# A change to a kernel

A Trainium2 kernel in Tile for eight cores. Each change is traced through the code before it is run; then its result is given, and at the end why.

## The inputs

From the reference program:

~~~python
kernel_name = 'mk_prb_d2_jaxref_r8_dec247'
~~~

The reference program's inputs, by name, type and shape, before any split over the cores:

~~~text
L0_attn_hidden_states: bfloat16 [1, 2048, 256]
L0_attn_w_qkv: bfloat16 [768, 256]
L0_attn_w_o: bfloat16 [256, 256]
L0_ffn_Wg: bfloat16 [16, 256]
L0_ffn_balance_bias: bfloat16 [16]
L0_ffn_W1: bfloat16 [16, 256, 128]
L0_ffn_W2: bfloat16 [16, 128, 256]
L1_attn_W: bfloat16 [256, 768]
L1_attn_b: bfloat16 [768]
L1_ffn_w_router: bfloat16 [256, 16]
L1_ffn_we1: bfloat16 [16, 256, 128]
L1_ffn_we3: bfloat16 [16, 256, 128]
L1_ffn_we2: bfloat16 [16, 128, 256]
L1_ffn_ws1: bfloat16 [256, 512]
L1_ffn_ws3: bfloat16 [256, 512]
L1_ffn_ws2: bfloat16 [512, 256]
~~~

## The kernel

This version passes the check below.

~~~python
import numpy as np
from contextlib import ExitStack
import concourse.bass as bass
import concourse.tile as tile
from concourse import mybir
BF = mybir.dt.bfloat16
F32 = mybir.dt.float32
ACT = mybir.ActivationFunctionType
ALU = mybir.AluOpType
AX = mybir.AxisListType
RG = [list(range(8))]
def input_shard_spec():
    return {}
def kernel(tc, ins, outs):
    with ExitStack() as es:
        es.enter_context(tc.manual_schedule(engines={mybir.EngineType.PE, mybir.EngineType.SP}))
        body(tc, tc.nc, ins, outs, es)
def body(tc, nc, ins, outs, es):
    V, S, G, T, SY = nc.vector, nc.scalar, nc.gpsimd, nc.tensor, nc.sync
    x = ins["L0_attn_hidden_states"]
    out = outs[0]
    const = es.enter_context(tc.tile_pool(name="const", bufs=1))
    big = es.enter_context(tc.tile_pool(name="big", bufs=1))
    work = es.enter_context(tc.tile_pool(name="work", bufs=3))
    ps = es.enter_context(tc.tile_pool(name="ps", bufs=2, space=bass.MemoryType.PSUM))
    dram = es.enter_context(tc.tile_pool(name="dram", bufs=1, space=bass.MemoryType.DRAM))
    pid = SY.partition_id()
    wqn = big.tile([128, 6, 256], BF, name="wqn")
    S.dma_start(out=wqn[:], in_=ins["L0_attn_w_qkv"].rearrange("(b p) h -> p b h", p=128))
    cst = np.zeros((128, 136), np.float32)
    cst[:, 0:128] = np.eye(128)
    for h in range(8):
        cst[:, 128 + h] = 0.25 * ((np.arange(128) // 16) == h)
    cstt = nc.inline_tensor(cst)
    cf = const.tile([128, 136], F32, name="cf")
    S.dma_start(out=cf[:], in_=cstt[:, :])
    x_own = big.tile([128, 2, 256], BF, name="x_own")
    xo = x[0].rearrange("(t q c) d -> q t c d", t=2, c=8)
    SY.dma_start(out=x_own[:], in_=xo[:, :, bass.ds(pid, 1), :].rearrange("q t c d -> q t (c d)"))
    tri = np.zeros((8, 128, 16), np.float32)
    kp = np.arange(128)[:, None]
    qq = np.arange(16)[None, :]
    for c in range(8):
        tri[c] = (8 * (kp % 16) + kp // 16 <= 8 * qq + c)
    maskf = const.tile([128, 16], F32, name="maskf")
    trit = nc.inline_tensor(tri)
    wgn = big.tile([16, 256], BF, name="wgn")
    SY.dma_start(out=wgn[:], in_=ins["L0_ffn_Wg"][:, :])
    bal = const.tile([128, 16], BF, name="bal")
    SY.dma_start(out=bal[:], in_=ins["L0_ffn_balance_bias"].rearrange("(o e) -> o e", o=1).broadcast_to([128, 16]))
    SY.dma_start(out=maskf[:], in_=trit[bass.ds(pid, 1), :, :].rearrange("c p q -> (c p) q"))
    w1 = big.tile([128, 16, 2, 128], BF, name="w1")
    for i in range(2):
        e8 = slice(8 * i, 8 * i + 8)
        SY.dma_start(out=w1[:, e8, :, :], in_=ins["L0_ffn_W1"][e8].rearrange("e (p c) h -> p e c h", c=2))
    start_order = ExitStack()
    start_order.enter_context(tc.manual_schedule(engines={mybir.EngineType.DVE, mybir.EngineType.Activation}))
    S.preload_act_table(ACT.Exp)
    ident = const.tile([128, 128], BF, name="ident")
    hmask = const.tile([128, 8], F32, name="hmask")
    mask = const.tile([128, 16], BF, name="mask")
    nhalf = const.tile([128, 4], F32, name="nhalf")
    zer = const.tile([128, 512], BF, name="zer")
    ones = const.tile([128, 128], BF, name="ones")
    bp = big.tile([128, 768], BF, name="bp")
    VO = big.tile([128, 2, 16, 17], BF, name="VO")
    V.memset(nhalf[:], -0.5)
    V.memset(zer[:], 0.0)
    V.memset(ones[:], 1.0)
    V.memset(VO[:, :, :, 16:17], 1.0)
    PD = [big.tile([128, 8, 128], BF, name=f"PD{k}") for k in range(8)]
    for k in range(1, 8):
        V.memset(PD[k][:, :, 0:16 * k], 0.0)
    G.memset(bp[:], 0.0)
    V.tensor_copy(ident[:], cf[:, 0:128])
    V.tensor_copy(hmask[:], cf[:, 128:136])
    hmb = const.tile([128, 8], BF, name="hmb")
    V.tensor_copy(hmb[:], cf[:, 128:136])
    def ln_stats(src, st, mv, ve, i):
        V.bn_stats(st[:, i, :], src[:, i, :])
        V.bn_aggr(mv[:, i, :], st[:, i, :])
        V.tensor_scalar(ve[:, i:i + 1], mv[:, i, 1:2], 1e-5, None, ALU.add)
    st = work.tile([128, 2, 6], F32, name="st", tag="st")
    mv = work.tile([128, 2, 2], F32, name="mv", tag="mv")
    rs = work.tile([128, 2], F32, name="rs", tag="rs")
    ve = work.tile([128, 2], F32, name="ve", tag="ve")
    xno = big.tile([128, 2, 256], BF, name="xno")
    xnoT = big.tile([128, 2, 2, 128], BF, name="xnoT")
    def transp(src, dst, t):
        pt = ps.tile([128, 2, 128], BF, name="pt", tag="m")
        for c in range(2):
            T.transpose(pt[:, c, :], src[:, t, c:256:2], ident[:])
        V.tensor_copy(dst[:, t, :, :], pt[:])
    wqT = big.tile([128, 2, 768], BF, name="wqT")
    def wprep(i):
        pw = ps.tile([128, 2, 256], BF, name="pw", tag="s")
        for c in range(2):
            for b in range(2):
                T.transpose(pw[:, c, 128 * b:128 * b + 128], wqn[:, 2 * i + b, c:256:2], ident[:])
        S.copy(wqT[:, :, 256 * i:256 * i + 256], pw[:])
    KO = big.tile([128, 2, 2, 128], BF, name="KO")
    KTg = [big.tile([128, 8, 256], BF, name=f"KTg{t}") for t in range(2)]
    KT = [big.tile([128, 2, 8, 128], BF, name=f"KT{t}") for t in range(2)]
    VA = [big.tile([128, 8, 272], BF, name=f"VA{t}") for t in range(2)]
    QT = big.tile([128, 2, 256], BF, name="QT")
    Qbd = big.tile([128, 2, 2, 8, 128], BF, name="Qbd")
    O = [None, None]
    def warm(n):
        for i in range(n):
            T.matmul(O[0][:].rearrange("p h e -> p (h e)"), zer[:, 0:128], zer[:, 0:272], start=False, stop=False, skip_group_check=True)
    def ozero(t):
        O[t] = ps.tile([128, 16, 17], F32, name=f"O{t}", tag="acc")
        T.matmul(O[t][:].rearrange("p h e -> p (h e)"), zer[:, 0:128], zer[:, 0:272], start=True, stop=False, skip_group_check=True)
    ozero(0)
    warm(13)
    wprep(1)
    wprep(2)
    wprep(0)
    wg0 = big.tile([128, 2, 16], BF, name="wg0")
    pg = ps.tile([128, 32], BF, name="pg", tag="m")
    for c in range(2):
        T.transpose(pg[:, 16 * c:16 * c + 16], wgn[:, c:256:2], ident[0:16, 0:16])
    for t in range(2):
        V.bn_stats(st[:, t, :], x_own[:, t, :])
    for t in range(2):
        V.bn_aggr(mv[:, t, :], st[:, t, :])
    V.tensor_scalar(ve[:], mv[:, :, 1], 1e-5, None, ALU.add)
    V.tensor_copy(mask[:], maskf[:])
    G.tensor_tensor(rs[:], ve[:], nhalf[:, 0:2], ALU.pow)
    for t in range(2):
        V.tensor_scalar(xno[:, t, :], x_own[:, t, :], mv[:, t, 0:1], rs[:, t:t + 1], ALU.subtract, ALU.mult)
    for t in range(2):
        transp(xno, xnoT, t)
        warm(1)
    V.tensor_copy(wg0[:], pg[:].rearrange("p (c e) -> p c e", c=2))
    hold = {}
    def router(xT, w, topk, l0, ts, nm):
        nt = len(ts)
        pl = ps.tile([128, nt, 16], F32, name="pl", tag="m")
        for i, t in enumerate(ts):
            for c in range(2):
                T.matmul(pl[:, i, :], xT[:, t, c, :], w[:, c, :], start=(c == 0), stop=(c == 1))
        sc = work.tile([128, nt, 24], F32, name=f"sc{nm}", tag="sc")
        sr = work.tile([128, nt, 24], F32, name=f"sr{nm}", tag="sr")
        m8 = work.tile([128, nt, 8], F32, name=f"m8{nm}", tag="m8")
        cw = work.tile([128, nt, 16], BF, name=f"cw{nm}", tag="cw")
        sm = work.tile([128, nt], F32, name=f"sm{nm}", tag="sm")
        V.memset(sc[:, :, 16:24], -1.0)
        if l0:
            zt = work.tile([128, nt, 16], F32, name=f"zt{nm}", tag="zt")
            V.tensor_tensor(zt[:], pl[:], bal[:].unsqueeze(1).broadcast_to([128, nt, 16]), ALU.add)
            V.tensor_scalar(zt[:], zt[:], -80.0, None, ALU.max)
            S.activation(zt[:], zt[:], ACT.Exp, scale=-1.0)
            hold["zt"] = zt
        else:
            mx = work.tile([128, nt], F32, name=f"mx{nm}", tag="mx")
            V.tensor_reduce(mx[:], pl[:], axis=AX.X, op=ALU.max, negate=True)
            for i in range(nt):
                S.activation(sc[:, i, 0:16], pl[:, i, :], ACT.Exp, bias=mx[:, i:i + 1])
        return lambda: router_b(topk, l0, nt, sc, sr, m8, cw, sm)
    def router_b(topk, l0, nt, sc, sr, m8, cw, sm):
        if l0:
            zt = hold["zt"]
            V.tensor_scalar(zt[:], zt[:], 1.0, None, ALU.add)
            V.reciprocal(sc[:, :, 0:16], zt[:])
        for i in range(nt):
            V.max(m8[:, i, :], sc[:, i, :])
        V.memset(m8[:, :, topk:8], -1.0)
        for i in range(nt):
            V.match_replace(sr[:, i, :], m8[:, i, :], sc[:, i, :], 0.0)
        V.tensor_tensor(sr[:, :, 0:16], sc[:, :, 0:16], sr[:, :, 0:16], ALU.subtract)
        V.tensor_reduce(sm[:], sr[:, :, 0:16], axis=AX.X, op=ALU.add)
        if l0:
            V.tensor_scalar(sm[:], sm[:], 1e-6, 2.0, ALU.add, ALU.mult)
        else:
            V.tensor_scalar(sm[:], sm[:], 1.25, None, ALU.mult)
        V.reciprocal(sm[:], sm[:])
        for i in range(nt):
            V.tensor_scalar(cw[:, i, :], sr[:, i, 0:16], sm[:, i:i + 1], None, ALU.mult)
        return cw
    def qproj(t):
        pq = ps.tile([128, 2, 128], F32, name="pq", tag="s")
        for b in range(2):
            for c in range(2):
                T.matmul(pq[:, b, :], wqT[:, c, 128 * b:128 * b + 128], xnoT[:, t, c, :], start=(c == 0), stop=(c == 1))
        S.copy(QT[:, :, 128 * t:128 * t + 128], pq[:])
    def qbd1(t, b, h, eng):
        src, dst = QT[:, b, 128 * t:128 * t + 128], Qbd[:, t, b, h, :]
        if eng is S:
            S.activation(dst, src, ACT.Copy, scale=hmask[:, h:h + 1])
        else:
            eng.tensor_scalar(dst, src, hmask[:, h:h + 1], None, ALU.mult)
    def krear(t, b):
        return V.tensor_copy(KT[t][:, b, :, :].rearrange("p k (r l) -> p k r l", l=16), KTg[t][:].rearrange("p r (b k l) -> p b k r l", b=2, l=16)[:, b, :, :, :])
    with tc.collective(replica_groups=RG, shared_outs=[KTg[0][:], VA[0][:], KTg[1][:], VA[1][:]], sems=4) as cc:
        for t in range(2):
            pk = ps.tile([128, 2, 128], F32, name="pk", tag="m")
            for b in range(2):
                for c in range(2):
                    T.matmul(pk[:, b, :], wqT[:, c, 256 + 128 * b:384 + 128 * b], xnoT[:, t, c, :], start=(c == 0), stop=(c == 1))
            S.copy(KO[:, t, :, :], pk[:])
            cc.remote_dma_broadcast_einops(KTg[t][:], KO[:, t, :, :].rearrange("p b q -> p (b q)"), remote_sem=cc.sems[2 * t], repeat="R p f -> S p R f")
            pv = ps.tile([128, 256], F32, name="pv", tag="m")
            for c in range(2):
                T.matmul(pv[:], xnoT[:, t, c, :], wqT[:, c, 512:768], start=(c == 0), stop=(c == 1))
            (V.tensor_copy if t == 0 else S.copy)(VO[:, t, :, 0:16], pv[:].rearrange("p (h e) -> p h e", h=16))
            cc.remote_dma_broadcast_einops(VA[t][:], VO[:, t, :, :].rearrange("p h e -> p (h e)"), remote_sem=cc.sems[2 * t + 1], repeat="R (k l) f -> S (R l) k f", sizes={"k": 8, "l": 16})
            qproj(t)
            if t == 0:
                for h in range(8):
                    qbd1(0, 0, h, V if h < 5 else S)
        for t in range(2):
            cc.wait_inc(cc.sems[2 * t], 16, acquire=[KTg[t][:]])
            cc.wait_inc(cc.sems[2 * t + 1], 16, acquire=[VA[t][:]])
    hold["rt0"] = router(xnoT, wg0, 2, True, [0, 1], "0")
    k00 = krear(0, 0)
    start_order.close()
    es.enter_context(tc.issue_after(k00.ins))
    for b in range(2):
        G.tensor_tensor(Qbd[:, 1, b, :, :], QT[:, b, 128:256].unsqueeze(1).broadcast_to([128, 8, 128]),
                        hmb[:].unsqueeze(2).broadcast_to([128, 8, 128]), ALU.mult)
    h0 = big.tile([128, 16, 256], BF, name="h0")
    hs0 = h0
    def l0_up(e2):
        ph = ps.tile([128, 2, 256], F32, name="ph", tag="m")
        for u in range(2):
            for c in range(2):
                T.matmul(ph[:, u, :].rearrange("p (t q) -> p t q", t=2), w1[:, 2 * e2 + u, c, :], xnoT[:, :, c, :], start=(c == 0), stop=(c == 1))
        th = work.tile([128, 2, 256], BF, name="th", tag="th", bufs=2)
        S.activation(th[:], ph[:], ACT.Tanh, scale=0.5)
        V.scalar_tensor_tensor(h0[:, 2 * e2:2 * e2 + 2, :], th[:], 1.0, ph[:], ALU.add, ALU.mult)
    won = big.tile([128, 2, 256], BF, name="won")
    w2 = big.tile([128, 16, 256], BF, name="w2")
    wr = big.tile([128, 2, 16], BF, name="wr")
    wL1 = big.tile([128, 2, 768], BF, name="wL1")
    ws1 = big.tile([128, 2, 512], BF, name="ws1")
    ws3 = big.tile([128, 2, 512], BF, name="ws3")
    ws2 = big.tile([128, 4, 256], BF, name="ws2")
    we1 = big.tile([128, 16, 2, 128], BF, name="we1")
    we3 = big.tile([128, 16, 2, 128], BF, name="we3")
    we2 = big.tile([128, 16, 256], BF, name="we2")
    def late1():
        first_late = SY.dma_start(out=won[:], in_=ins["L0_attn_w_o"].rearrange("(b p) h -> p b h", p=128))
        tc.add_manual_dep(first_late.ins, cc.last_trigger.ins.name, mybir.DependencyInfo(mybir.DependencyClass.Sync, mybir.DependencyReason.DATA), reason="load order")
    def late1b():
        SY.dma_start(out=w2[:], in_=ins["L0_ffn_W2"].rearrange("e h d -> h e d"))
    def late2():
        SY.dma_start(out=wr[:], in_=ins["L1_ffn_w_router"].rearrange("(p c) e -> p c e", c=2))
        SY.dma_start(out=bp[0:1, :], in_=ins["L1_attn_b"].rearrange("(o e) -> o e", o=1))
    def late2b():
        SY.dma_start(out=wL1[:], in_=ins["L1_attn_W"].rearrange("(p c) o -> p c o", c=2))
    def late3():
        SY.dma_start(out=ws1[:], in_=ins["L1_ffn_ws1"].rearrange("(p c) o -> p c o", c=2))
        SY.dma_start(out=ws3[:], in_=ins["L1_ffn_ws3"].rearrange("(p c) o -> p c o", c=2))
        SY.dma_start(out=ws2[:], in_=ins["L1_ffn_ws2"].rearrange("(c p) o -> p c o", p=128))
        for i in range(2):
            e8 = slice(8 * i, 8 * i + 8)
            SY.dma_start(out=we1[:, e8, :, :], in_=ins["L1_ffn_we1"][e8].rearrange("e (p c) h -> p e c h", c=2))
            SY.dma_start(out=we3[:, e8, :, :], in_=ins["L1_ffn_we3"][e8].rearrange("e (p c) h -> p e c h", c=2))
        SY.dma_start(out=we2[:], in_=ins["L1_ffn_we2"].rearrange("e h d -> h e d"))
    def bounce1(cw, nt, nm):
        pc = ps.tile([16, nt, 128], BF, name="pc", tag="m")
        for i in range(nt):
            T.transpose(pc[:, i, :], cw[:, i, :], ident[:])
        cwT = work.tile([16, nt, 128], BF, name=f"cwT{nm}", tag="cwT")
        V.tensor_copy(cwT[:], pc[:])
        cd = dram.tile([16, nt * 128], BF, name=f"cd{nm}")
        SY.dma_start(out=cd[:], in_=cwT[:].rearrange("p a b -> p (a b)"))
        return cd
    def bounce2(cd, nt, nm):
        cwb = big.tile([128, 16, nt * 128], BF, name=f"cwb{nm}")
        SY.dma_start(out=cwb[:], in_=cd[:].unsqueeze(0).broadcast_to([128, 16, nt * 128]))
        return cwb
    def unit(t, b, kt, last):
        kh, kk = kt // 8, kt % 8
        diag = kh == t
        q0 = 16 * kk if diag else 0
        n = 128 - q0
        sp = ps.tile([128, 2, 4, 128], F32, name="sp", tag="s")
        spv = sp[:].rearrange("p a h q -> p a (h q)")[:, :, 0:4 * n].rearrange("p a (h q) -> p a h q", h=4)
        for hv in range(2):
            T.matmul(spv[:, hv, :, :], KT[kh][:, b, kk, :], Qbd[:, t, b, 4 * hv:4 * hv + 4, q0:128], start=True, stop=True)
        if diag:
            P = PD[kk]
        else:
            P = work.tile([128, 8, 128], BF, name="P", tag="P", bufs=4)
        S.activation(P[:, :, q0:128].rearrange("p (a h) q -> p a h q", a=2), spv, ACT.Exp)
        if diag:
            pm = P[:, :, q0:q0 + 16]
            V.tensor_tensor(pm, pm, mask[:].unsqueeze(1).broadcast_to([128, 8, 16]), ALU.mult)
        def pv():
            for h in range(8):
                T.matmul(O[t][:, 8 * b + h, :], P[:, h, :], VA[kh][:, kk, 17 * (8 * b + h):17 * (8 * b + h) + 17], start=False, stop=last, skip_group_check=True)
        return pv
    KS = [[0, 7, 1, 6, 2, 5, 3, 4], [0, 15, 1, 14, 2, 13, 3, 12, 4, 11, 5, 10, 6, 9, 7, 8]]
    units = [(t, b, k) for t in range(2) for b in range(2) for k in KS[t]]
    hooks = {i: [] for i in range(-1, 48)}
    def attention():
        pend = []
        for i, (t, b, k) in enumerate(units):
            nx = unit(t, b, k, k == KS[t][-1])
            for f in hooks[i]:
                f()
            if len(pend) == 2:
                pend.pop(0)()
            pend.append(nx)
        for f in pend:
            f()
    woT = big.tile([128, 2, 256], BF, name="woT")
    def wo_prep():
        pw = ps.tile([128, 2, 256], BF, name="pw2", tag="m")
        for c in range(2):
            for b in range(2):
                T.transpose(pw[:, c, 128 * b:128 * b + 128], won[:, b, 128 * c:128 * c + 128], ident[:])
        V.tensor_copy(woT[:], pw[:])
    def hs(t, i):
        (V if t == 0 else G).tensor_tensor(hs0[:, 4 * i:4 * i + 4, 128 * t:128 * t + 128], h0[:, 4 * i:4 * i + 4, 128 * t:128 * t + 128],
                                           hold["cwb0"][:, 4 * i:4 * i + 4, 128 * t:128 * t + 128], ALU.mult)
    x1 = [big.tile([128, 1, 256], F32, name=f"x1_{t}") for t in range(2)]
    xn1T = big.tile([128, 2, 2, 128], BF, name="xn1T")
    qkvb = big.tile([128, 2, 6, 128], BF, name="qkvb")
    stat = big.tile([128, 2, 6], F32, name="stat")
    def yz_init():
        hold["yz"] = ps.tile([128, 2, 256], F32, name="yz", tag="acc")
        hold["y", 0], hold["y", 1] = hold["yz"][:, 0, :], hold["yz"][:, 1, :]
        T.matmul(hold["yz"][:].rearrange("p a b -> p (a b)"), zer[:, 0:128], zer[:], start=True, stop=False, skip_group_check=True)
    def y_moe(t, es):
        for e in es:
            T.matmul(hold["y", t], hs0[:, e, 128 * t:128 * t + 128], w2[:, e, :], start=False, stop=False, skip_group_check=True)
    def post_a(t):
        rec = work.tile([128, 16], F32, name="rec", tag="rec")
        V.reciprocal(rec[:], O[t][:, :, 16])
        at = work.tile([128, 16, 16], BF, name="at", tag="at")
        V.tensor_tensor(at[:], O[t][:, :, 0:16], rec[:].unsqueeze(2).broadcast_to([128, 16, 16]), ALU.mult)
        pa = ps.tile([128, 2, 128], BF, name="pa", tag="m")
        for c in range(2):
            T.transpose(pa[:, c, :], at[:].rearrange("p h e -> p (h e)")[:, 128 * c:128 * c + 128], ident[:])
        aT = work.tile([128, 2, 128], BF, name="aT", tag="aT")
        V.tensor_copy(aT[:], pa[:])
        hold["aT", t] = aT
    def post_b(t):
        y = hold["y", t]
        for c in range(2):
            T.matmul(y, hold["aT", t][:, c, :], woT[:, c, :], start=False, stop=(c == 1), skip_group_check=True)
        V.tensor_tensor(x1[t][:, 0, :], y, x_own[:, t, :], ALU.add)
        st = work.tile([128, 1, 6], F32, name="st1", tag="st")
        mv = work.tile([128, 1, 2], F32, name="mv1", tag="mv")
        rs = work.tile([128, 1], F32, name="rs1", tag="rs")
        ve = work.tile([128, 1], F32, name="ve1", tag="ve")
        ln_stats(x1[t], st, mv, ve, 0)
        G.tensor_tensor(rs[:], ve[:], nhalf[:, 0:1], ALU.pow)
        hold["ln", t] = (mv, rs)
    def post_b2(t):
        mv, rs = hold["ln", t]
        xn = work.tile([128, 2, 256], BF, name="xn1", tag="xn1")
        V.tensor_scalar(xn[:, t, :], x1[t][:, 0, :], mv[:, 0, 0:1], rs[:, 0:1], ALU.subtract, ALU.mult)
        hold["xn", t] = xn
    def post_c(t):
        transp(hold["xn", t], xn1T, t)
    def qkv1(t, j):
        pp = ps.tile([128, 2, 128], F32, name="pp", tag="m")
        for u in range(2):
            o = 256 * j + 128 * u
            for c in range(2):
                T.matmul(pp[:, u, :], wL1[:, c, o:o + 128], xn1T[:, t, c, :], start=(c == 0), stop=False)
            T.matmul(pp[:, u, :], bp[:, o:o + 128], ones[:], start=False, stop=True)
        (V if t == 0 else S).copy(qkvb[:, t, 2 * j:2 * j + 2, :], pp[:]) if t == 1 else V.tensor_copy(qkvb[:, t, 2 * j:2 * j + 2, :], pp[:])
        jk = work.tile([128, 128], BF, name="jk", tag="jk")
        a, c = (2 * j, 2 * j) if j < 2 else (2, 4)
        for u in range(2):
            if t == 1 and j < 2:
                S.activation(jk[:], pp[:, u, :], ACT.Square, accum_out=stat[:, t, 2 * j + u:2 * j + u + 1])
                continue
            V.tensor_tensor_reduce(jk[:], qkvb[:, t, a + u, :], qkvb[:, t, c + u, :], 1.0, 0.0, ALU.mult, ALU.add, stat[:, t, 2 * j + u:2 * j + u + 1])
    z = [None, None]
    def zinit(t):
        if t == 0:
            z[t] = hold["yz"][:, 0, :]
            T.matmul(z[t], zer[:, 0:128], zer[:, 0:256], start=True, stop=False, skip_group_check=True)
        else:
            z[t] = ps.tile([128, 256], F32, name=f"z{t}", tag="acc")[:]
            T.matmul(z[t], zer[:, 0:128], zer[:, 0:256], start=True, stop=False, skip_group_check=True)
    def blk_w(i):
        if i == 4:
            return (lambda u, c: ws1[:, c, 128 * u:128 * u + 128]), (lambda u, c: ws3[:, c, 128 * u:128 * u + 128]), (lambda u: ws2[:, u, :])
        return (lambda u, c: we1[:, 4 * i + u, c, :]), (lambda u, c: we3[:, 4 * i + u, c, :]), (lambda u: we2[:, 4 * i + u, :])
    def l1_up(t, i, silu):
        wa, wb, _ = blk_w(i)
        pab = ps.tile([128, 2, 4, 128], F32, name="pab", tag="s")
        pa, pb = pab[:, 0, :, :], pab[:, 1, :, :]
        for w, p in ((wa, pa), (wb, pb)):
            for u in range(4):
                for c in range(2):
                    T.matmul(p[:, u, :], w(u, c), xn1T[:, t, c, :], start=(c == 0), stop=(c == 1))
        l1_act(t, i, 0, 4, pa, pb, silu)
    def l1_up2(t, i, v):
        wa, wb, _ = blk_w(i)
        pab = ps.tile([128, 2, 2, 128], F32, name="pab2", tag="m")
        for a, w in enumerate((wa, wb)):
            for u in range(2):
                for c in range(2):
                    T.matmul(pab[:, a, u, :], w(2 * v + u, c), xn1T[:, t, c, :], start=(c == 0), stop=(c == 1))
        l1_act(t, i, 2 * v, 2, pab[:, 0, :, :], pab[:, 1, :, :], False)
    def l1_act(t, i, u0, n, pa, pb, silu):
        if (t, i) not in hold:
            hold[t, i] = work.tile([128, 4, 128], BF, name="hh", tag="hh", bufs=6)
        hh = hold[t, i][:, u0:u0 + n, :]
        sl = work.tile([128, 4, 128], BF, name="sl", tag="sl")[:, 0:n, :]
        if silu:
            S.activation(sl, pa, ACT.Silu)
            V.scalar_tensor_tensor(hh, sl, 0.2 if i == 4 else 1.0, pb, ALU.mult, ALU.mult)
        else:
            S.activation(sl, pa, ACT.Tanh, scale=0.5)
            s2 = work.tile([128, 4, 128], BF, name="s2", tag="s2")[:, 0:n, :]
            V.scalar_tensor_tensor(s2, sl, 1.0, pa, ALU.add, ALU.mult)
            V.scalar_tensor_tensor(hh, s2, 0.1 if i == 4 else 0.5, pb, ALU.mult, ALU.mult)
    def l1_cw(t, i, cwap, eng):
        h2 = work.tile([128, 4, 128], BF, name="h2", tag="h2", bufs=4)
        eng.tensor_tensor(h2[:], hold[t, i][:], cwap, ALU.mult)
        hold[t, i] = h2
    def l1_down(t, i):
        _, _, wd = blk_w(i)
        for u in range(4):
            T.matmul(z[t], hold[t, i][:, u, :], wd(u), start=False, stop=False, skip_group_check=True)
    def rt(t):
        hold["rt", t] = router(xn1T, wr, 4, False, [t], f"1{t}")
    def rt_b(t):
        hold["cw", t] = hold["rt", t]()
    def bnc1(t):
        hold["cd", t] = bounce1(hold["cw", t], 1, f"1{t}")
    def bnc2(t):
        hold["cwb", t] = bounce2(hold["cd", t], 1, f"1{t}")
    def rt0_b():
        hold["cw0"] = hold["rt0"]()
    def bn0a():
        hold["cd0"] = bounce1(hold["cw0"], 2, "0")
    def bn0b():
        hold["cwb0"] = bounce2(hold["cd0"], 2, "0")
    def at(i, *fs):
        hooks[i].extend(fs)
    late1()
    l0_up(0)
    l0_up(1)
    at(0, lambda: krear(0, 1), rt0_b)
    for h in range(8):
        at(1 + h // 2, lambda h=h: qbd1(0, 1, h, V))
    for i in range(2, 8):
        at([1, 3, 6, 8, 10, 12][i - 2], lambda i=i: l0_up(i))
    at(4, bn0a, late1b, late2, late2b, bn0b, late3)
    at(9, wo_prep)
    at(11, yz_init)
    at(12, lambda: krear(1, 0))
    at(14, lambda: krear(1, 1))
    for i in range(4):
        at(13 + i, lambda i=i: hs(0, i))
        at(16, lambda i=i: hs(1, i))
    for i in range(8):
        at([15, 16, 16, 17, 17, 18, 18, 19][i], lambda i=i: y_moe(0, [2 * i, 2 * i + 1]))
    at(18, lambda: post_a(0), lambda: ozero(1))
    at(20, lambda: post_b(0))
    at(23, lambda: post_b2(0))
    at(24, lambda: post_c(0))
    at(26, lambda: rt(0))
    at(27, lambda: rt_b(0))
    for j in range(3):
        at(26 + j, lambda j=j: qkv1(0, j))
    at(30, lambda: bnc1(0), lambda: bnc2(0))
    at(31, lambda: zinit(0))
    for k, (i, v) in enumerate([(4, 0), (4, 1), (0, 0), (0, 1), (1, 0), (1, 1), (2, 0), (2, 1)]):
        at(31 + 2 * k, lambda i=i, v=v: l1_up2(0, i, v))
    at(37, lambda: l1_down(0, 4))
    for i in range(3):
        at(39 + 4 * i, lambda i=i: l1_cw(0, i, hold["cwb", 0][:, 4 * i:4 * i + 4, :], G))
    for i in range(2):
        at(43 + 4 * i, lambda i=i: l1_down(0, i))
    for i in range(8):
        at([32, 34, 36, 38, 40, 42, 44, 46][i], lambda i=i: y_moe(1, [2 * i, 2 * i + 1]))
    attention()
    l1_up2(0, 3, 0)
    post_a(1)
    l1_up2(0, 3, 1)
    post_b(1)
    l1_down(0, 2)
    post_b2(1)
    post_c(1)
    l1_cw(0, 3, hold["cwb", 0][:, 12:16, :], V)
    rt(1)
    for j in range(3):
        qkv1(1, j)
    rt_b(1)
    sall = big.tile([128, 8, 12], F32, name="sall")
    with tc.collective(replica_groups=RG, shared_outs=[sall[:]], sems=1) as cc:
        (recv,) = cc.sems
        cc.remote_dma_broadcast_einops(sall[:], stat[:].rearrange("p t f -> p (t f)"), remote_sem=recv, repeat="R p f -> S p R f")
        cc.wait_inc(recv, 16, acquire=[sall[:]])
    zinit(1)
    cw1 = hold["cw", 1]
    def cwb1(i):
        pcw = ps.tile([128, 4, 128], F32, name="pcw", tag="m")
        for u in range(4):
            T.matmul(pcw[:, u, :], cw1[:, 0, 4 * i + u:4 * i + u + 1].broadcast_to([128, 128]), ident[:], start=True, stop=True)
        cwsb = work.tile([128, 4, 128], BF, name="cwsb", tag="cwsb")
        S.copy(cwsb[:], pcw[:])
        return cwsb
    l1_up(1, 4, True)
    l1_down(0, 3)
    l1_up(1, 0, True)
    l1_cw(1, 0, cwb1(0)[:], V)
    l1_down(1, 4)
    tot = work.tile([128, 6], F32, name="tot", tag="tot")
    V.tensor_reduce(tot[:], sall[:].rearrange("p r (t f) -> p f (r t)", t=2), axis=AX.X, op=ALU.add)
    cc_ = work.tile([128, 2], F32, name="cc_", tag="cc_")
    V.tensor_tensor(cc_[:], tot[:, 0:2], tot[:, 2:4], ALU.mult)
    rq = work.tile([128, 2], F32, name="rq", tag="rq")
    G.tensor_tensor(rq[:], cc_[:], nhalf[:, 0:2], ALU.pow)
    V.tensor_tensor(rq[:], rq[:], tot[:, 4:6], ALU.mult)
    dg = work.tile([128, 2, 128], BF, name="dg", tag="dg")
    for u in range(2):
        V.tensor_scalar(dg[:, u, :], ident[:], rq[:, u:u + 1], None, ALU.mult)
    ov = out[0].rearrange("(t q c) d -> q t c d", t=2, c=8)
    def final(t):
        for u in range(2):
            T.matmul(z[t][:, 128 * u:128 * u + 128], qkvb[:, t, u, :], dg[:, u, :], start=False, stop=True, skip_group_check=True)
        fin = big.tile([128, 256], BF, name=f"fin{t}")
        every = big.tile([128, 8, 256], BF, name=f"every{t}")
        V.tensor_tensor(fin[:], z[t], x1[t][:, 0, :], ALU.add)
        with tc.collective(replica_groups=RG, shared_outs=[every[:]], sems=1) as cc:
            (recv,) = cc.sems
            cc.remote_dma_broadcast_einops(every[:], fin[:], remote_sem=recv, repeat="R p f -> S p R f")
            cc.wait_inc(recv, 16, acquire=[every[:]])
        SY.dma_start(out=ov[:, t, :, :], in_=every[:])
    l1_up(1, 1, True)
    l1_cw(1, 1, cwb1(1)[:], V)
    l1_down(1, 0)
    l1_up(1, 2, True)
    l1_cw(1, 2, cwb1(2)[:], V)
    final(0)
    l1_down(1, 1)
    l1_up(1, 3, True)
    l1_cw(1, 3, cwb1(3)[:], V)
    l1_down(1, 2)
    l1_down(1, 3)
    final(1)
~~~

## The check

Each version is built for the chip and then run in the instruction-level simulator with its race detector on. The run must end, and the outputs must be finite and agree with the reference within bounds. A version can fail by a data race, a semaphore race, a deadlock, NaN or inf, wrong values, a read of memory that it has not written, or a refusal by the build. The simulator fills memory that was never written with NaN and refuses most reads of bytes that still belong to an earlier tile. Tile gives a tile its slot at its first write; tiles of one tag take their slots in the order in which the code first writes them, while other ready work may be reordered; a deadlock over slots is found when the kernel is built.

## Change 1, to the kernel above

~~~diff
--- before.py
+++ after.py
@@ -292,7 +292,7 @@
             for h in range(8):
                 T.matmul(O[t][:, 8 * b + h, :], P[:, h, :], VA[kh][:, kk, 17 * (8 * b + h):17 * (8 * b + h) + 17], start=False, stop=last, skip_group_check=True)
         return pv
-    KS = [[0, 7, 1, 6, 2, 5, 3, 4], [0, 15, 1, 14, 2, 13, 3, 12, 4, 11, 5, 10, 6, 9, 7, 8]]
+    KS = [[0, 4, 3, 5, 2, 6, 1, 7], [0, 8, 1, 9, 2, 10, 3, 11, 4, 12, 5, 13, 6, 14, 7, 15]]
     units = [(t, b, k) for t in range(2) for b in range(2) for k in KS[t]]
     hooks = {i: [] for i in range(-1, 48)}
     def attention():
@@ -446,7 +446,7 @@
         at(1 + h // 2, lambda h=h: qbd1(0, 1, h, V))
     for i in range(2, 8):
         at([1, 3, 6, 8, 10, 12][i - 2], lambda i=i: l0_up(i))
-    at(4, bn0a, late1b, late2, late2b, bn0b, late3)
+    at(4, late1b, bn0a, late2, late2b, bn0b, late3)
     at(9, wo_prep)
     at(11, yz_init)
     at(12, lambda: krear(1, 0))
@@ -455,89 +455,197 @@
         at(13 + i, lambda i=i: hs(0, i))
         at(16, lambda i=i: hs(1, i))
     for i in range(8):
-        at([15, 16, 16, 17, 17, 18, 18, 19][i], lambda i=i: y_moe(0, [2 * i, 2 * i + 1]))
+        at(18 + i // 2 * 2, lambda i=i: y_moe(0, [2 * i, 2 * i + 1]))
     at(18, lambda: post_a(0), lambda: ozero(1))
-    at(20, lambda: post_b(0))
-    at(23, lambda: post_b2(0))
-    at(24, lambda: post_c(0))
-    at(26, lambda: rt(0))
-    at(27, lambda: rt_b(0))
+    at(25, lambda: post_b(0))
+    at(28, lambda: post_b2(0))
+    at(29, lambda: post_c(0))
+    at(31, lambda: rt(0))
+    at(32, lambda: rt_b(0))
     for j in range(3):
-        at(26 + j, lambda j=j: qkv1(0, j))
-    at(30, lambda: bnc1(0), lambda: bnc2(0))
-    at(31, lambda: zinit(0))
-    for k, (i, v) in enumerate([(4, 0), (4, 1), (0, 0), (0, 1), (1, 0), (1, 1), (2, 0), (2, 1)]):
-        at(31 + 2 * k, lambda i=i, v=v: l1_up2(0, i, v))
-    at(37, lambda: l1_down(0, 4))
-    for i in range(3):
-        at(39 + 4 * i, lambda i=i: l1_cw(0, i, hold["cwb", 0][:, 4 * i:4 * i + 4, :], G))
-    for i in range(2):
-        at(43 + 4 * i, lambda i=i: l1_down(0, i))
+        at(31 + j, lambda j=j: qkv1(0, j))
+    at(35, lambda: bnc1(0), lambda: bnc2(0))
+    at(36, lambda: zinit(0))
+    for k, (i, v) in enumerate([(4, 0), (4, 1), (0, 0), (0, 1)]):
+        at([35, 37, 40, 43][k], lambda i=i, v=v: l1_up2(0, i, v))
+    at(41, lambda: l1_down(0, 4))
     for i in range(8):
-        at([32, 34, 36, 38, 40, 42, 44, 46][i], lambda i=i: y_moe(1, [2 * i, 2 * i + 1]))
+        at([34, 36, 38, 39, 41, 42, 44, 45][i], lambda i=i: y_moe(1, [2 * i, 2 * i + 1]))
     attention()
-    l1_up2(0, 3, 0)
-    post_a(1)
-    l1_up2(0, 3, 1)
-    post_b(1)
-    l1_down(0, 2)
+    es.enter_context(tc.manual_schedule(engines={mybir.EngineType.DVE, mybir.EngineType.Activation, mybir.EngineType.Pool}))
+    def up_pe(t, i, us=(0, 1, 2, 3)):
+        wa, wb, _ = blk_w(i)
+        n = len(us)
+        pab = ps.tile([128, 2, n, 128], F32, name=f"pab{n}", tag="s" if n == 4 else "m")
+        for a, w in enumerate((wa, wb)):
+            for k, u in enumerate(us):
+                for c in range(2):
+                    T.matmul(pab[:, a, k, :], w(u, c), xn1T[:, t, c, :], start=(c == 0), stop=(c == 1))
+        return pab
+    def up_act(t, i, pab):
+        sl = work.tile([128, 4, 128], BF, name="sl", tag="sl", bufs=4)[:, 0:pab[:].shape[2], :]
+        S.activation(sl, pab[:, 0, :, :], ACT.Silu)
+        return sl
+    def up_dve(t, i, pab, sl, u0=0):
+        if (t, i) not in hold:
+            hold[t, i] = work.tile([128, 4, 128], BF, name="hh", tag="hh", bufs=6)
+        V.scalar_tensor_tensor(hold[t, i][:, u0:u0 + pab[:].shape[2], :], sl, 0.2 if i == 4 else 1.0, pab[:, 1, :, :], ALU.mult, ALU.mult)
+    cwt0 = lambda i: hold["cwb", 0][:, 4 * i:4 * i + 4, :]
+    S.preload_act_table(ACT.Silu)
+    p1a = up_pe(0, 1, (0, 1))
+    rec = work.tile([128, 16], F32, name="rec", tag="rec")
+    V.reciprocal(rec[:], O[1][:, :, 16])
+    att = work.tile([128, 16, 16], BF, name="at", tag="at")
+    V.tensor_tensor(att[:], O[1][:, :, 0:16], rec[:].unsqueeze(2).broadcast_to([128, 16, 16]), ALU.mult)
+    s1a = up_act(0, 1, p1a)
+    pa = ps.tile([128, 2, 128], BF, name="pa", tag="m")
+    for c in range(2):
+        T.transpose(pa[:, c, :], att[:].rearrange("p h e -> p (h e)")[:, 128 * c:128 * c + 128], ident[:])
+    l1_cw(0, 0, cwt0(0), G)
+    aT = work.tile([128, 2, 128], BF, name="aT", tag="aT")
+    V.tensor_copy(aT[:], pa[:])
+    up_dve(0, 1, p1a, s1a, 0)
+    p1b = up_pe(0, 1, (2, 3))
+    s1b = up_act(0, 1, p1b)
+    y = hold["y", 1]
+    for c in range(2):
+        T.matmul(y, aT[:, c, :], woT[:, c, :], start=False, stop=(c == 1), skip_group_check=True)
+    V.tensor_tensor(x1[1][:, 0, :], y, x_own[:, 1, :], ALU.add)
+    p2 = up_pe(0, 2)
+    s2 = up_act(0, 2, p2)
+    st = work.tile([128, 1, 6], F32, name="st1", tag="st")
+    mv = work.tile([128, 1, 2], F32, name="mv1", tag="mv")
+    rs = work.tile([128, 1], F32, name="rs1", tag="rs")
+    ve = work.tile([128, 1], F32, name="ve1", tag="ve")
+    ln_stats(x1[1], st, mv, ve, 0)
+    G.tensor_tensor(rs[:], ve[:], nhalf[:, 0:1], ALU.pow)
+    hold["ln", 1] = (mv, rs)
+    up_dve(0, 1, p1b, s1b, 2)
+    l1_down(0, 0)
+    p3 = up_pe(0, 3)
+    s3 = up_act(0, 3, p3)
     post_b2(1)
+    l1_cw(0, 1, cwt0(1), G)
     post_c(1)
-    l1_cw(0, 3, hold["cwb", 0][:, 12:16, :], V)
-    rt(1)
-    for j in range(3):
-        qkv1(1, j)
-    rt_b(1)
+    pl = ps.tile([128, 16], F32, name="pl1", tag="m")
+    for c in range(2):
+        T.matmul(pl[:], xn1T[:, 1, c, :], wr[:, c, :], start=(c == 0), stop=(c == 1))
+    sc = work.tile([128, 1, 24], F32, name="scq", tag="sc")
+    sr = work.tile([128, 1, 24], F32, name="srq", tag="sr")
+    m8 = work.tile([128, 1, 8], F32, name="m8q", tag="m8")
+    sm = work.tile([128, 1], F32, name="smq", tag="sm")
+    mx = work.tile([128, 1], F32, name="mxq", tag="mx")
+    th = work.tile([128, 16], F32, name="thq", tag="thq")
+    cw1 = work.tile([128, 1, 16], BF, name="cwq", tag="cwq")
+    V.memset(sc[:, :, 16:24], -1.0)
+    V.tensor_reduce(mx[:], pl[:], axis=AX.X, op=ALU.max)
+    V.tensor_scalar(mx[:], mx[:], -0.5, None, ALU.mult)
+    S.activation(th[:], pl[:], ACT.Tanh, scale=0.5, bias=mx[:, 0:1])
+    up_dve(0, 2, p2, s2)
+    p4 = up_pe(1, 4)
+    s4 = up_act(1, 4, p4)
+    l1_cw(0, 2, cwt0(2), G)
+    dn = work.tile([128, 16], F32, name="dnq", tag="dnq")
+    V.tensor_scalar(dn[:], th[:], -1.0, 1.0, ALU.mult, ALU.add)
+    V.reciprocal(dn[:], dn[:])
+    V.scalar_tensor_tensor(sc[:, 0, 0:16], th[:], 1.0, dn[:], ALU.add, ALU.mult)
+    V.max(m8[:, 0, :], sc[:, 0, :])
+    V.memset(m8[:, :, 4:8], -1.0)
+    V.match_replace(sr[:, 0, :], m8[:, 0, :], sc[:, 0, :], 0.0)
+    V.tensor_tensor(sr[:, :, 0:16], sc[:, :, 0:16], sr[:, :, 0:16], ALU.subtract)
+    V.tensor_reduce(sm[:], sr[:, :, 0:16], axis=AX.X, op=ALU.add)
+    V.tensor_scalar(sm[:], sm[:], 1.25, None, ALU.mult)
+    V.reciprocal(sm[:], sm[:])
+    V.tensor_scalar(cw1[:, 0, :], sr[:, 0, 0:16], sm[:, 0:1], None, ALU.mult)
+    up_dve(0, 3, p3, s3)
+    l1_cw(0, 3, cwt0(3), G)
+    l1_down(0, 1)
+    def qkv_pe(j):
+        pp = ps.tile([128, 2, 128], F32, name="pp", tag="m")
+        for u in range(2):
+            o = 256 * j + 128 * u
+            for c in range(2):
+                T.matmul(pp[:, u, :], wL1[:, c, o:o + 128], xn1T[:, 1, c, :], start=(c == 0), stop=False)
+            T.matmul(pp[:, u, :], bp[:, o:o + 128], ones[:], start=False, stop=True)
+        S.copy(qkvb[:, 1, 2 * j:2 * j + 2, :], pp[:])
+        if j < 2:
+            jk = work.tile([128, 128], BF, name="jk", tag="jk")
+            for u in range(2):
+                S.activation(jk[:], pp[:, u, :], ACT.Square, accum_out=stat[:, 1, 2 * j + u:2 * j + u + 1])
+    qkv_pe(0)
+    qkv_pe(1)
+    up_dve(1, 4, p4, s4)
+    zinit(1)
+    p0 = up_pe(1, 0)
+    s0 = up_act(1, 0, p0)
+    qkv_pe(2)
+    jk = work.tile([128, 128], BF, name="jk", tag="jk")
+    for u in range(2):
+        V.tensor_tensor_reduce(jk[:], qkvb[:, 1, 2 + u, :], qkvb[:, 1, 4 + u, :], 1.0, 0.0, ALU.mult, ALU.add, stat[:, 1, 4 + u:5 + u])
     sall = big.tile([128, 8, 12], F32, name="sall")
     with tc.collective(replica_groups=RG, shared_outs=[sall[:]], sems=1) as cc:
         (recv,) = cc.sems
         cc.remote_dma_broadcast_einops(sall[:], stat[:].rearrange("p t f -> p (t f)"), remote_sem=recv, repeat="R p f -> S p R f")
         cc.wait_inc(recv, 16, acquire=[sall[:]])
-    zinit(1)
-    cw1 = hold["cw", 1]
-    def cwb1(i):
+    def pcw_pe(i):
         pcw = ps.tile([128, 4, 128], F32, name="pcw", tag="m")
         for u in range(4):
             T.matmul(pcw[:, u, :], cw1[:, 0, 4 * i + u:4 * i + u + 1].broadcast_to([128, 128]), ident[:], start=True, stop=True)
         cwsb = work.tile([128, 4, 128], BF, name="cwsb", tag="cwsb")
         S.copy(cwsb[:], pcw[:])
         return cwsb
-    l1_up(1, 4, True)
+    l1_down(0, 2)
+    c0 = pcw_pe(0)
+    up_dve(1, 0, p0, s0)
+    l1_down(1, 4)
+    p1 = up_pe(1, 1)
+    s1 = up_act(1, 1, p1)
     l1_down(0, 3)
-    l1_up(1, 0, True)
-    l1_cw(1, 0, cwb1(0)[:], V)
-    l1_down(1, 4)
+    l1_cw(1, 0, c0[:], V)
+    c1 = pcw_pe(1)
     tot = work.tile([128, 6], F32, name="tot", tag="tot")
     V.tensor_reduce(tot[:], sall[:].rearrange("p r (t f) -> p f (r t)", t=2), axis=AX.X, op=ALU.add)
     cc_ = work.tile([128, 2], F32, name="cc_", tag="cc_")
     V.tensor_tensor(cc_[:], tot[:, 0:2], tot[:, 2:4], ALU.mult)
     rq = work.tile([128, 2], F32, name="rq", tag="rq")
     G.tensor_tensor(rq[:], cc_[:], nhalf[:, 0:2], ALU.pow)
+    up_dve(1, 1, p1, s1)
     V.tensor_tensor(rq[:], rq[:], tot[:, 4:6], ALU.mult)
     dg = work.tile([128, 2, 128], BF, name="dg", tag="dg")
     for u in range(2):
         V.tensor_scalar(dg[:, u, :], ident[:], rq[:, u:u + 1], None, ALU.mult)
     ov = out[0].rearrange("(t q c) d -> q t c d", t=2, c=8)
+    fin = [big.tile([128, 256], BF, name=f"fin{t}") for t in range(2)]
+    every = [big.tile([128, 8, 256], BF, name=f"every{t}") for t in range(2)]
     def final(t):
         for u in range(2):
             T.matmul(z[t][:, 128 * u:128 * u + 128], qkvb[:, t, u, :], dg[:, u, :], start=False, stop=True, skip_group_check=True)
-        fin = big.tile([128, 256], BF, name=f"fin{t}")
-        every = big.tile([128, 8, 256], BF, name=f"every{t}")
-        V.tensor_tensor(fin[:], z[t], x1[t][:, 0, :], ALU.add)
-        with tc.collective(replica_groups=RG, shared_outs=[every[:]], sems=1) as cc:
-            (recv,) = cc.sems
-            cc.remote_dma_broadcast_einops(every[:], fin[:], remote_sem=recv, repeat="R p f -> S p R f")
-            cc.wait_inc(recv, 16, acquire=[every[:]])
-        SY.dma_start(out=ov[:, t, :, :], in_=every[:])
-    l1_up(1, 1, True)
-    l1_cw(1, 1, cwb1(1)[:], V)
+        V.tensor_tensor(fin[t][:], z[t], x1[t][:, 0, :], ALU.add)
     l1_down(1, 0)
-    l1_up(1, 2, True)
-    l1_cw(1, 2, cwb1(2)[:], V)
-    final(0)
-    l1_down(1, 1)
-    l1_up(1, 3, True)
-    l1_cw(1, 3, cwb1(3)[:], V)
-    l1_down(1, 2)
-    l1_down(1, 3)
-    final(1)
+    p2 = up_pe(1, 2)
+    s2 = up_act(1, 2, p2)
+    l1_cw(1, 1, c1[:], V)
+    c2 = pcw_pe(2)
+    with tc.collective(replica_groups=RG, shared_outs=[every[0][:], every[1][:]], sems=3) as cc:
+        final(0)
+        cc.remote_dma_broadcast_einops(every[0][:], fin[0][:], remote_sem=cc.sems[0], repeat="R p f -> S p R f")
+        cc.wait_inc(cc.sems[0], 16, acquire=[every[0][:]])
+        SY.dma_start(out=ov[:, 0, :, :], in_=every[0][:])
+        up_dve(1, 2, p2, s2)
+        l1_down(1, 1)
+        p3 = up_pe(1, 3)
+        s3 = up_act(1, 3, p3)
+        l1_cw(1, 2, c2[:], V)
+        c3 = pcw_pe(3)
+        l1_down(1, 2)
+        up_dve(1, 3, p3, s3)
+        l1_cw(1, 3, c3[:], V)
+        l1_down(1, 3)
+        final(1)
+        for i in range(2):
+            r = slice(64 * i, 64 * i + 64)
+            cc.remote_dma_broadcast_einops(every[1][r, :, :], fin[1][r, :], remote_sem=cc.sems[1 + i], repeat="R p f -> S p R f")
+        for i in range(2):
+            r = slice(64 * i, 64 * i + 64)
+            cc.wait_inc(cc.sems[1 + i], 16, acquire=[every[1][r, :, :]])
+            SY.dma_start(out=ov[r, 1, :, :], in_=every[1][r, :, :])
~~~

### Trace

1. The diff, hunk by hunk.
- `KS`: new key-tile order for both query halves. It touches `PD`, `P`, tag `s` and the `stop=last` flag.
- Hook 4: `late1b` now comes before `bn0a`, which changes the SP queue order.
- Hooks: `y_moe(0)` moves to 18..24, `post_b(0)` to 25, its followers to 28..33, `bnc` to 35 and `zinit(0)` to 36. `y_moe(1)` moves to 34, 36, 38, 39, 41, 42, 44, 45. `l1_up2` shrinks to four calls, with one `l1_down` at 41. These touch the `yz` bank, `z[0]` and tags `m`, `hh`.
- Tail: DVE, Activation and Pool become manually ordered. `up_pe`/`up_act`/`up_dve` replace `l1_up`. The router for t=1 is written with Tanh. `qkv_pe` and `pcw_pe` are added. Tag `sl` asks for `bufs=4`.
- Final: one collective with three semaphores, with the second broadcast split into two 64-partition halves.

2. `KS`. `KS[0]` holds 0..7 once each and ends at 7. `KS[1]` holds 0..15 once each and ends at 15. Unit 17 is (t=1, b=0, k=8), which reads `KT[1][:, 0, 0, :]`, written by `krear(1, 0)` at hook 12. Unit 33 reads b=1, written at hook 14. Diagonal tiles reuse `PD[kk]` with the same kk, so the zeroed columns 0:16*kk stay valid. Reuse of one `PD` is 8 or more units apart, while the pv lag is two units. This closes.

3. Hook 4. `bn0a` defines `hold["cd0"]` before `bn0b` reads it, and `late1b` only loads `w2`. `rt0_b` at hook 0 supplies `cw0`. This closes.

4. `O` and y for t=0. In iteration i the hooks run before pv(i-2). pv(15) is issued at i=17, so `post_a(0)` at 18 sees a full `O[0]`. `ozero(1)` at 18 precedes pv(16) in the same iteration. `y_moe(0)` runs two pairs at each of 18, 20, 22 and 24, so all 16 experts are in before `post_b(0)` at 25. This closes for half 0.

5. The `yz` bank. `hold["yz"]` is [128, 2, 256] F32, which is 2048 bytes per partition: exactly one bank. Half 0 is `hold["y", 0]`, later `z[0]`; half 1 is `hold["y", 1]`. `yz_init` at 11 writes zeros over the whole bank with start=True. `zinit(0)` runs
`T.matmul(z[t], zer[:, 0:128], zer[:, 0:256], start=True, ...)`
on half 0. Does start=True touch only half 0? The Trainium skill, on PSUM, says that a first matmul clears the written-bits of the whole 2 KiB bank over the quadrants it writes, leaving the data, and that the next accumulating matmul onto cleared bits overwrites. So half 1 loses its bits.

6. Order around that clear. Before the change `zinit(0)` was at 31 and the first `y_moe(1)` at 32, so nothing of half 1 was lost. Now `zinit(0)` is at 36 and the first `y_moe(1, [0, 1])` is at 34. PE is manually scheduled, so it keeps code order. By hand:
- 34: experts 0 and 1 accumulate onto half 1; bits are set.
- 36: hook 36 has `zinit(0)` registered first, then `y_moe(1, [2, 3])`. `zinit(0)` sets half 0's bits and clears half 1's.
- 36: expert 2 with start=False finds clear bits in half 1 and overwrites the sum of experts 0 and 1. Expert 3 then adds.
- 38..45: experts 4 to 15 add.
- Tail: the `woT` matmuls add, then `V.tensor_tensor(x1[1][:, 0, :], y, ...)` reads.

The contribution of experts 0 and 1 is missing from every t=1 token. `skip_group_check=True` is on these calls, and the skill says that the chip raises no error in this case.

7. Does the loss matter? `hs0` holds h0 times the routing weight, zero for experts not chosen. Each token takes 2 of 16 experts, so with roughly even routing about a quarter of t=1 tokens use expert 0 or 1. Each such token loses one whole term of its layer-0 mixture, often about half of it. That feeds `x1[1]`, its layer norm, the router, and the output residual. Through `stat` it also reaches the scale `rq`. The values stay finite, because half 1 is overwritten by a finite product.

8. Tail, tag `s` (two slots): p2, p3, p4, p0, p1, p2, p3. p4 needs p2's slot, and `up_dve(0, 2, p2, s2)` stands just before it. p0 needs p3's, and `up_dve(0, 3, ...)` stands earlier. p1 needs p4's, with `up_dve(1, 4, ...)` earlier. The last two follow `up_dve(1, 0, ...)` and `up_dve(1, 1, ...)`. Every release precedes the next claim in code order, so in-order engines cannot form a cycle here.

9. Tag `m`: p1a, pa, p1b, pt, pl1, three pp, then pcw. p1b follows `up_dve(0, 1, p1a, s1a, 0)`, pt follows the `aT` copy, pl1 follows `up_dve(0, 1, p1b, ...)`, and the first pp follows pt's copy. The second pp follows the reads of `pl`, and the rest follow `S.copy`/Square. Each m tile is at most 2 KiB. Tag `acc`: `z1` takes the slot of `O[1]`, whose last reader is the `att` multiply. No cycle.

10. `hh` (six slots): (1,0) is the seventh and takes (0,4)'s slot, read last at hook 41. (1,1) takes (0,0)'s, released by `l1_cw(0, 0, ...)`. `h2` (four slots): the fifth tile, from `l1_cw(1, 0, ...)`, follows `l1_down(0, 0)`. `sl`: at most three are live, so three or four slots serve. How the builder treats the differing `bufs` for one tag is not printed.

11. Router: with th = tanh((x - max)/2), (1+th)/(1-th) equals exp(x - max). th is at most 0 up to rounding, so 1-th stays near 1 to 2 and the reciprocal is finite. `sc` columns 16:24 are set to -1 first, and `cw1` is written before `pcw_pe`. Pool's operands are SBUF tiles only.

12. Final collective: `sems[0]`, `sems[1]` and `sems[2]` serve one broadcast each, and each is waited for 16 before its `every` slice is stored. The two 64-partition slices are disjoint. `fin[1]` is written before both sends. Nothing conflicts in the printed lines.

13. Weighing. The clear at hook 36 between hook 34 and the later `y_moe(1)` calls is certain on every schedule, because PE order is fixed. Slots, semaphores and operands show no earlier stop. The forecast is finite but wrong output, mostly on the t=1 half; what remains is the chance that the bounds are wide enough to hide the missing terms.

Verdict before the run: it gives wrong values (chance of passing: 8 in 100).

### Result

The version was refused by the build.

~~~text
AssertionError: In a pool, same tags must have the same bufs, align_bytes and offset, but bufs 4 != 3 or align_bytes 32 != 32 or offset None != None for sl
~~~

## Trying a fix

Step 10 noticed the differing `bufs` of tag `sl` but left its treatment open. The build requires equality: 4 is the change's `up_act`; 3 is the `work` default taken by `l1_act`, still called through `l1_up2`. Writing `bufs=4` in `l1_act` keeps the change's count. No other tag differs so.

~~~diff
--- before.py
+++ after.py
@@ -406,5 +406,5 @@
             hold[t, i] = work.tile([128, 4, 128], BF, name="hh", tag="hh", bufs=6)
         hh = hold[t, i][:, u0:u0 + n, :]
-        sl = work.tile([128, 4, 128], BF, name="sl", tag="sl")[:, 0:n, :]
+        sl = work.tile([128, 4, 128], BF, name="sl", tag="sl", bufs=4)[:, 0:n, :]
         if silu:
             S.activation(sl, pa, ACT.Silu)
~~~

Both `sl` requests then ask for 4 slots, so the build should pass this assertion. The fourth slot costs 1 KiB per partition, in a total of roughly 195 KiB by count. The patch leaves the fault of step 6: `zinit(0)` at hook 36 clears the written-bits of half 1 after `y_moe(1, [0, 1])` at hook 34. Wrong values are the likely next result. Chance of passing: 7 in 100.

The patched version gave wrong values.

~~~text
AssertionError: relative error 2.411385e-02 > 2e-2
assert 0.024113850539027145 < 0.02
~~~

### A second try, on top of the first

The first try's cause stands: the build passes, and the fault it hid shows, 0.0241 against 0.02. Step 6 found it. `yz` fills one bank. The change put `y_moe(1, [0, 1])` at hook 34 and `zinit(0)` at 36, whose `start=True` clears the bank's written-bits in half 1 too. `y_moe(1, [2, 3])`, registered later at 36, then overwrites the sum of experts 0 and 1. `zinit(0)` has to come before the first `y_moe(1)` and after `post_b(0)` at 25 has read half 0. Hook 33 satisfies both, leaves the change's `y_moe(1)` spread alone, and precedes the first `l1_down(0, 4)` at 41. Half 1 is then still zero, so expert 0's overwrite loses nothing. `zinit(1)` needs no move: `z1` is a separate tile in tag `acc`.

~~~diff
--- before.py
+++ after.py
@@ -466,5 +466,5 @@
         at(31 + j, lambda j=j: qkv1(0, j))
     at(35, lambda: bnc1(0), lambda: bnc2(0))
-    at(36, lambda: zinit(0))
+    at(33, lambda: zinit(0))
     for k, (i, v) in enumerate([(4, 0), (4, 1), (0, 0), (0, 1)]):
         at([35, 37, 40, 43][k], lambda i=i, v=v: l1_up2(0, i, v))
~~~

All 16 experts of half 1 now follow the only later clear of the bank, in fixed PE order, so experts 0 and 1 stay in the sum. The zero write still waits for the read of half 0 in `post_b(0)`, and no slot or semaphore is added. The remaining risk is a further error of rounding or routing, for instance in the Tanh router, within a bound missed by only 0.0041. Chance of passing: 86 in 100.

The patched version passed the check.

The first run shows that the `bufs=4` hunk clears the refusal. The second shows that moving `zinit(0)` then brings the error within the bound; the move was not run alone, and the patched version was not run on a chip. Together the hunks cure both faults. They give up only the change's hook 36 for `zinit(0)`. Starting `y_moe(1)` at hook 36, where `zinit(0)` is registered first, is another place to mend.

## Why change 1 failed

The refusal rests on a rule that the message itself states: the requests for one tag in a pool must have the same `bufs`, `align_bytes` and `offset`; here only `bufs` differs. Before the change `l1_act` held the only request for tag `sl`, so nothing could differ from it.

The wrong values rest on the Trainium skill's PSUM page: a start matmul clears the written-bits of the whole bank. Before the change, every `y_moe(1)` call came after `zinit(0)`.

On a chip. The build refuses this version, so no program exists and nothing reaches a chip.

The trace in hindsight. Step 10 went wrong. It noticed the clash and let it go: "How the builder treats the differing `bufs` for one tag is not printed." The rule is not printed before the run, but one tag names one set of slots, and the two requests give two sizes for it. Elsewhere an explicit count is kept alike across sites, as with `tag="hh", bufs=6`, which appears in both `l1_act` and `up_dve`. That contrast marked `sl` as an oversight. A refusal by the build comes before any value is computed, so it should have ranked first.

Steps 5 and 6 hold: the run of the first try gave wrong values, and moving `zinit(0)` to 33 then sufficed. The error was 0.0241 against a bound of 0.02, so the chance in step 13 that the bounds would hide the loss was a real one, narrowly missed.

Step 13 said "Slots, semaphores and operands show no earlier stop", which is false: the two counts for the slots of tag `sl` stop the build. Step 2 also miscounted when it put the uses of one `PD` tile "8 or more units apart". `PD[1]` is used at unit 14 (t=0, b=1, k=1) and again at unit 19 (t=1, b=0, k=9), five units later. That is still more than the lag of two, so its conclusion stands.

To carry over. When a change adds a second `tile()` call for an existing tag, compare its `bufs`, `align_bytes` and `offset` with every other call on that tag in the same pool, counting the pool's default for `bufs` where none is given. A mismatch stops the build before any fault in values can show. When two sums share a PSUM bank and the same quadrants, also check that no start matmul of one falls between the accumulating matmuls of the other.
